# A change to a kernel

A Trainium2 kernel in Tile. Each change is traced through the code before it is run; then its result is given, and at the end why.

## The reference

~~~python
import numpy as np
import jax
import jax.numpy as jnp
def _softmax(x, axis=-1):
    return jax.nn.softmax(x, axis=axis)
def _gelu(x):
    return jax.nn.gelu(x, approximate=True)
def _silu(x):
    return jax.nn.silu(x)
def _sigmoid(x):
    return jax.nn.sigmoid(x)
def _layernorm(x, axis=-1, eps=1e-5):
    m = jnp.mean(x, axis=axis, keepdims=True)
    v = jnp.var(x, axis=axis, keepdims=True)
    return (x - m) / jnp.sqrt(v + eps)
def _scatter_add(tgt, idx, src, axis=0):
    return tgt.at[idx].add(src)
def _segment_sum(src, seg, n):
    return jax.ops.segment_sum(src, seg, n)
kernel_name = 'mk_conv_preact_d2_conv_nchw384_e232f1'
def setup_inputs(seed: int = 0):
    np.random.seed(seed)
    _w = jnp.asarray
    def _rec_inputs():
        import jax
        import jax.numpy as jnp
        _gk = jax.random.key(seed)
        x = -0.0001538 + 1 * jax.random.normal(jax.random.fold_in(_gk, 1), (16, 384, 32, 32), jnp.float32)
        return x
    x = _rec_inputs()
    def _L0_conv_setup():
        import jax, jax.numpy as jnp
        import numpy as np
        B, C, H, W = (16, 384, 32, 32)
        NUM_HEADS = 8
        HEAD_DIM = C // NUM_HEADS
        SCALE = HEAD_DIM ** (-0.5)
        key = jax.random.key(seed)
        k0, k1, k2, k3 = jax.random.split(key, 4)
        s = 0.02
        return {'x': jax.random.normal(k0, (B, C, H, W), dtype=jnp.float32), 'w_qkv': jax.random.normal(k1, (3 * C, C), dtype=jnp.float32) * s, 'w_proj': jax.random.normal(k2, (C, C), dtype=jnp.float32) * s, 'b_proj': jax.random.normal(k3, (C,), dtype=jnp.float32) * s}
    _L0_conv_all = _L0_conv_setup()
    _L0_conv_in = {k: v for k, v in _L0_conv_all.items() if k in ('w_qkv', 'w_proj', 'b_proj', )}
    del _L0_conv_all
    def _L1_conv_setup():
        import jax, jax.numpy as jnp
        import numpy as np
        STRIDE = 1
        PAD = 3
        def _dwconv(x, w, stride, pad):
            C = x.shape[1]
            return jax.lax.conv_general_dilated(x, w, window_strides=(stride, stride), padding=[(pad, pad), (pad, pad)], dimension_numbers=('NCHW', 'OIHW', 'NCHW'), feature_group_count=C)
        key = jax.random.key(seed)
        k1, k2 = jax.random.split(key)
        x = jax.random.normal(k1, (16, 384, 64, 64), dtype=jnp.float32)
        k_sz = 7
        fan_out = 1 * k_sz * k_sz
        std = np.sqrt(2.0 / fan_out).astype(np.float32)
        weight = jax.random.normal(k2, (384, 1, k_sz, k_sz), dtype=jnp.float32) * std
        return {'x': x, 'weight': weight}
    _L1_conv_all = _L1_conv_setup()
    _L1_conv_in = {k: v for k, v in _L1_conv_all.items() if k in ('weight', )}
    del _L1_conv_all
    return {
        "x": x,
        "L0_conv_w_qkv": _L0_conv_in["w_qkv"],
        "L0_conv_w_proj": _L0_conv_in["w_proj"],
        "L0_conv_b_proj": _L0_conv_in["b_proj"],
        "L1_conv_weight": _L1_conv_in["weight"],
    }
def reference(x, L0_conv_w_qkv, L0_conv_w_proj, L0_conv_b_proj, L1_conv_weight):
    import jax
    import jax.numpy as jnp
    def _L0_conv_ref(x, w_qkv, w_proj, b_proj):
        import jax, jax.numpy as jnp
        import numpy as np
        B, C, H, W = (16, 384, 32, 32)
        NUM_HEADS = 8
        HEAD_DIM = C // NUM_HEADS
        SCALE = HEAD_DIM ** (-0.5)
        b, c, h, w = x.shape
        n = h * w
        xt = x.reshape(b, c, n).transpose(0, 2, 1)
        qkv = jnp.einsum('bnc,oc->bno', xt, w_qkv)
        qkv = qkv.reshape(b, n, 3, NUM_HEADS, HEAD_DIM).transpose(2, 0, 3, 1, 4)
        q, k, v = (qkv[0], qkv[1], qkv[2])
        attn = jnp.einsum('bhnd,bhmd->bhnm', q, k) * SCALE
        attn = jax.nn.softmax(attn, axis=-1)
        out = jnp.einsum('bhnm,bhmd->bhnd', attn, v)
        out = out.transpose(0, 2, 1, 3).reshape(b, n, c)
        out = jnp.einsum('bnc,oc->bno', out, w_proj) + b_proj
        return out.transpose(0, 2, 1).reshape(b, c, h, w)
    def _L1_conv_ref(x, weight):
        import jax, jax.numpy as jnp
        import numpy as np
        STRIDE = 1
        PAD = 3
        def _dwconv(x, w, stride, pad):
            C = x.shape[1]
            return jax.lax.conv_general_dilated(x, w, window_strides=(stride, stride), padding=[(pad, pad), (pad, pad)], dimension_numbers=('NCHW', 'OIHW', 'NCHW'), feature_group_count=C)
        w_sym = (weight + jnp.rot90(weight, k=1, axes=(2, 3)) + jnp.rot90(weight, k=2, axes=(2, 3)) + jnp.rot90(weight, k=3, axes=(2, 3))) * 0.25
        return _dwconv(x, w_sym, STRIDE, PAD)
    def _gn(v, G=32, eps=1e-5):
        B_, C_, H_, W_ = v.shape
        g = v.reshape(B_, G, C_ // G, H_, W_)
        m = jnp.mean(g, axis=(2, 3, 4), keepdims=True)
        s = jnp.var(g, axis=(2, 3, 4), keepdims=True)
        return ((g - m) / jnp.sqrt(s + eps)).reshape(v.shape)
    def _ln_c(v, eps=1e-6):
        m = jnp.mean(v, axis=1, keepdims=True)
        s = jnp.var(v, axis=1, keepdims=True)
        return (v - m) / jnp.sqrt(s + eps)
    def _ln_t(v, eps=1e-5):
        m = jnp.mean(v, axis=-1, keepdims=True)
        s = jnp.var(v, axis=-1, keepdims=True)
        return (v - m) / jnp.sqrt(s + eps)
    def _to_tokens(v):
        B_, C_, H_, W_ = v.shape
        return v.reshape(B_, C_, H_ * W_).transpose(0, 2, 1)
    def _from_tokens(t, like):
        B_, C_, H_, W_ = like.shape
        return t.transpose(0, 2, 1).reshape(B_, C_, H_, W_)
    x = x + _L0_conv_ref(_gn(x), L0_conv_w_qkv, L0_conv_w_proj, L0_conv_b_proj)
    x = x + _L1_conv_ref(_gn(x), L1_conv_weight)
    return x
~~~

## The kernel

This version passes the check below.

~~~python
import heapq
from collections import deque
from contextlib import ExitStack
import concourse.bass as bass
import concourse.tile as tile
from concourse import mybir
from concourse.masks import make_identity
from concourse._compat import with_exitstack
F32 = mybir.dt.float32
I32 = mybir.dt.int32
AF = mybir.ActivationFunctionType
ALU = mybir.AluOpType
AX = mybir.AxisListType
P = 128
HEADS = 8
GROUPS = 32
EPS = 1e-5
SUM_LOW, SUM_HIGH = 1e-20, 1e20
def head_rows(C):
    D = C // HEADS
    rows = []
    for t in range(3):
        for j in range(2):
            rows += [(2 * t + j) * D + d for d in range(D)]
            rows += [(6 + j) * D + 16 * t + d for d in range(16)]
    return rows
@with_exitstack
def kernel_body(
    ctx: ExitStack,
    tc: tile.TileContext,
    x: bass.AP,
    w_qk_t: bass.AP,
    w_v_t: bass.AP,
    w_proj_t: bass.AP,
    b_proj: bass.AP,
    w_conv: bass.AP,
    out: bass.AP,
):
    nc = tc.nc
    B, C, H, W = x.shape
    N = H * W
    NK = C // P
    D = C // HEADS
    NP = HEADS // 2
    NT = N // P
    HALF = N // 2
    KS = w_conv.shape[2]
    PAD = KS // 2
    SCALE = D ** (-0.5)
    U = NP * B
    PER = C // GROUPS
    SC = 2 * N // P
    VW = HEADS * (D + 1) + 64 - (D + 1)
    TAPS = sorted(
        ((i - PAD, j - PAD) for i in range(KS) for j in range(KS)), key=lambda t: t != (0, 0)
    )
    consts = ctx.enter_context(tc.tile_pool(name="consts", bufs=1))
    again = consts.tile([1, 1], I32, name="again")
    wsym = consts.tile([P, NK, KS, KS], F32, name="wsym")
    with tc.tile_pool(name="wcpool", bufs=1) as wcpool:
        wc = wcpool.tile([P, NK, KS, KS], F32, name="wc")
        nc.gpsimd.dma_start(
            wc.rearrange("p k i j -> p k (i j)"),
            w_conv.rearrange("(k p) o i j -> p k (o i j)", p=P),
        )
        w90 = wcpool.tile([P, NK, KS, KS], F32, name="w90")
        nc.vector.tensor_tensor(
            w90, wc, wc[:, :, :, ::-1].rearrange("p k a b -> p k b a"), ALU.add
        )
        nc.vector.tensor_tensor(wc, w90, w90[:, :, ::-1, ::-1], ALU.add)
        nc.vector.tensor_scalar(wsym, wc, 0.25, None, ALU.mult)
    def run(general):
        tag = "g" if general else "f"
        with ExitStack() as stack:
            if not general:
                stack.enter_context(tc.manual_schedule())
            def pool(name, bufs, **kw):
                return stack.enter_context(tc.tile_pool(name=f"{name}_{tag}", bufs=bufs, **kw))
            wpool = pool("wpool", 1)
            xpool = pool("xpool", 1)
            rpool = pool("rpool", 6)
            npool = pool("npool", 6)
            qkpool = pool("qkpool", 5)
            epool = pool("epool", 6)
            opool = pool("opool", 6)
            tpool = pool("tpool", 2)
            small = pool("small", 2)
            ddram = pool("ddram", 3, space=bass.MemoryType.DRAM)
            ps_s = pool("ps_s", 3, space=bass.MemoryType.PSUM)
            ps_o = pool("ps_o", 2, space=bass.MemoryType.PSUM)
            def psum(name):
                return ps_s.tile([P, 2, HALF], F32, tag="s", name=name)
            xns, x1s, qks, os_, accs, es, xn1s = {}, {}, {}, {}, {}, {}, {}
            def flat(t):
                return t.rearrange("p h n -> p (h n)")
            def halves(t):
                return t.rearrange("p (h n) -> p h n", h=2)
            def load_x(b):
                xns[b] = xpool.tile([P, NK, N], F32, tag="x", name=f"x_{b}")
                for k in range(NK):
                    nc.sync.dma_start(
                        xns[b][:, k, :], x[b, k * P : (k + 1) * P].rearrange("p h w -> p (h w)")
                    )
            load_x(0)
            wqk = wpool.tile([P, NK, 2, NK, P], F32, name="wqk")
            nc.sync.dma_start(
                wqk.rearrange("p k s t c -> p k (s t c)"), w_qk_t.rearrange("(k p) c -> p k c", p=P)
            )
            wv = wpool.tile([P, NK, C], F32, name="wv")
            nc.sync.dma_start(wv, w_v_t.rearrange("(k p) c -> p k c", p=P))
            wp = wpool.tile([P, NK, C], F32, name="wp")
            nc.sync.dma_start(wp, w_proj_t.rearrange("(k p) c -> p k c", p=P))
            bp = wpool.tile([P, NK], F32, name="bp")
            with nc.allow_non_contiguous_dma(reason="one small vector"):
                nc.sync.dma_start(bp, b_proj.rearrange("(k p) -> p k", p=P))
            mhalf = wpool.tile([GROUPS, 1], F32, name="mhalf")
            nc.gpsimd.memset(mhalf, -0.5)
            sums = wpool.tile([P, U, SC], F32, name="sums")
            vs = []
            for i in range(2):
                t = wpool.tile([P, NT, VW], F32, name=f"v_{i}")
                nc.gpsimd.memset(t, 1.0)
                vs.append(t)
            ident = wpool.tile([P, P], F32, name="ident")
            make_identity(nc, ident)
            class Stats:
                def __init__(self, name):
                    self.name = name
                    self.bs = small.tile([P, NK, 12], F32, tag="bs", name=f"bs_{name}")
                def channels(self, src, k):
                    for h in range(2):
                        nc.vector.bn_stats(
                            self.bs[:, k, 6 * h : 6 * h + 6], src[:, h * HALF : (h + 1) * HALF]
                        )
                def gather(self):
                    ch_d = ddram.tile([C, 12], F32, tag="ch", name=f"ch_{self.name}")
                    nc.gpsimd.dma_start(ch_d.rearrange("(k p) s -> p k s", p=P), self.bs)
                    self.gs = small.tile([GROUPS, PER * 12], F32, tag="gs", name=f"gs_{self.name}")
                    nc.gpsimd.dma_start(self.gs, ch_d.rearrange("(g e) s -> g (e s)", e=PER))
                def groups(self):
                    mv = small.tile([GROUPS, 2], F32, tag="mv", name=f"mv_{self.name}")
                    nc.vector.bn_aggr(mv, self.gs)
                    ve = small.tile([GROUPS, 1], F32, tag="ve", name=f"ve_{self.name}")
                    nc.gpsimd.tensor_scalar(ve, mv[:, 1:2], EPS, None, ALU.add)
                    af = small.tile([GROUPS, 2], F32, tag="af", name=f"af_{self.name}")
                    nc.gpsimd.tensor_tensor(af[:, 0:1], ve, mhalf, ALU.pow)
                    nc.gpsimd.tensor_tensor(af[:, 1:2], mv[:, 0:1], af[:, 0:1], ALU.mult)
                    nc.gpsimd.tensor_scalar(af[:, 1:2], af[:, 1:2], -1.0, None, ALU.mult)
                    gr_d = ddram.tile([GROUPS, PER, 2], F32, tag="gr", name=f"gr_{self.name}")
                    nc.gpsimd.dma_start(
                        gr_d, af.unsqueeze(1).to_broadcast([GROUPS, PER, 2])
                    )
                    self.sc = small.tile([P, NK, 2], F32, tag="sc", name=f"sc_{self.name}")
                    nc.gpsimd.dma_start(
                        self.sc, gr_d.rearrange("g e s -> (g e) s").rearrange("(k p) s -> p k s", p=P)
                    )
                def apply(self, dst, src, k):
                    nc.scalar.activation(
                        dst,
                        src,
                        AF.Identity,
                        bias=self.sc[:, k, 1:2],
                        scale=self.sc[:, k, 0:1],
                    )
                def apply_aside(self, dst, src, k):
                    nc.gpsimd.tensor_scalar(
                        dst, src, self.sc[:, k, 0:1], self.sc[:, k, 1:2], ALU.mult, ALU.add
                    )
            def qk_step(b, t, s):
                u = NP * b + t
                if s == 0:
                    qks[u] = qkpool.tile([P, 2, N], F32, tag="qk", name=f"qk_{u}")
                ps = psum(f"ps_qk_{u}_{s}")
                for k in range(NK):
                    for h in range(2):
                        nc.tensor.matmul(
                            ps[:, h, :],
                            lhsT=wqk[:, k, s, t, :],
                            rhs=xns[b][:, k, h * HALF : (h + 1) * HALF],
                            start=(k == 0),
                            stop=(k == NK - 1),
                        )
                nc.scalar.copy(halves(qks[u][:, s, :]), ps)
            def qk_rest(b):
                u = NP * b + NK
                qks[u] = qkpool.tile([P, 2, N], F32, tag="qk", name=f"qk_{u}")
                for t in range(NK):
                    for j in range(2):
                        r = 64 * j
                        nc.sync.dma_start(
                            qks[u][r + 16 * t : r + 16 * t + 16],
                            qks[NP * b + t][r + D : r + 64],
                        )
            def v_step(b, t2):
                ps = psum(f"ps_v_{b}_{t2}")
                for j in range(2):
                    t = 2 * t2 + j
                    for k in range(NK):
                        nc.tensor.matmul(
                            ps[:, j, 0:C],
                            lhsT=xns[b][:, k, t * P : (t + 1) * P],
                            rhs=wv[:, k, :],
                            start=(k == 0),
                            stop=(k == NK - 1),
                        )
                for j in range(2):
                    dst = vs[b % 2][:, 2 * t2 + j, 0 : HEADS * (D + 1)]
                    nc.scalar.copy(
                        dst.rearrange("p (h d) -> p h d", d=D + 1)[:, :, 0:D],
                        ps[:, j, 0:C].rearrange("p (h d) -> p h d", d=D),
                    )
            def v_of(u, i, j):
                b, p = divmod(u, NP)
                c = (2 * p + j) * (D + 1)
                return vs[b % 2][:, i, c : c + 64]
            def s_step(n):
                u, h, i = n // (2 * NT), n // NT % 2, n % NT
                ps = psum(f"ps_s_{n}")
                for j in range(2):
                    r = slice(64 * j, 64 * j + D)
                    nc.tensor.matmul(
                        ps[:, j, :],
                        lhsT=qks[u][r, 1, i * P : (i + 1) * P],
                        rhs=qks[u][r, 0, h * HALF : (h + 1) * HALF],
                        start=True,
                        stop=True,
                    )
                es[n] = epool.tile([P, 2, HALF], F32, tag="e", name=f"e_{n}")
                nc.scalar.activation(es[n], ps, AF.Exp, scale=SCALE)
            def av_step(n):
                u, h, i = n // (2 * NT), n // NT % 2, n % NT
                if i == 0:
                    accs[u, h] = ps_o.tile([P, HALF], F32, tag="acc", name=f"acc_{u}_{h}")
                e = es.pop(n)
                for j in range(2):
                    nc.tensor.matmul(
                        accs[u, h][64 * j : 64 * j + 64, :],
                        lhsT=v_of(u, i, j),
                        rhs=e[:, j, :],
                        start=(i == 0),
                        stop=(i == NT - 1),
                    )
            def take(u, h):
                if h == 0:
                    os_[u] = opool.tile([P, N], F32, tag="o", name=f"o_{u}")
                nc.scalar.copy(os_[u][:, h * HALF : (h + 1) * HALF], accs.pop((u, h)))
            def sums_out(u):
                sum_d = ddram.tile([2, N], F32, tag="sum", name=f"sum_{u}")
                for j in range(2):
                    r = 64 * j + D
                    nc.sync.dma_start(sum_d[j : j + 1, :], os_[u][r : r + 1, :])
                nc.sync.dma_start(sums[:, u, :], sum_d.rearrange("j (p c) -> (j p) c", c=SC))
            invs = {}
            def invert(u):
                rec = small.tile([P, SC], F32, tag="rec", name=f"rec_{u}")
                nc.vector.reciprocal(rec, sums[:, u, :])
                inv_d = ddram.tile([2, N], F32, tag="inv", name=f"inv_{u}")
                nc.sync.dma_start(inv_d.rearrange("j (p c) -> (j p) c", c=SC), rec)
                invs[u] = tpool.tile([P, N], F32, tag="t", name=f"inv_{u}")
                for j in range(2):
                    nc.sync.dma_start(
                        invs[u][64 * j : 64 * j + 64, :], inv_d[j : j + 1, :].to_broadcast([64, N])
                    )
            def divide(u):
                b, p = divmod(u, NP)
                nc.vector.tensor_tensor(os_[u], os_[u], invs.pop(u), ALU.mult)
                if p == NP - 1:
                    for t in range(NK):
                        for j in range(2):
                            r = 64 * j
                            nc.sync.dma_start(
                                os_[NP * b + t][r + D : r + 64, :],
                                os_[u][r + 16 * t : r + 16 * t + 16, :],
                            )
            def proj_step(b, o):
                ps = psum(f"ps_proj_{b}_{o}")
                for t in range(NK):
                    for h in range(2):
                        nc.tensor.matmul(
                            ps[:, h, :],
                            lhsT=wp[:, t, o * P : (o + 1) * P],
                            rhs=os_[NP * b + t][:, h * HALF : (h + 1) * HALF],
                            start=(t == 0),
                            stop=(t == NK - 1),
                        )
                x1s[b, o] = rpool.tile([P, N], F32, tag="x1", name=f"x1_{b}_{o}")
                nc.scalar.activation(halves(x1s[b, o]), ps, AF.Identity, bias=bp[:, o : o + 1])
                nc.gpsimd.dma_start(
                    x1s[b, o],
                    x[b, o * P : (o + 1) * P].rearrange("p h w -> p (h w)"),
                    accum_op=ALU.add,
                )
            def region(d):
                return slice(max(0, -d), H - max(0, d)), slice(max(0, d), H - max(0, -d))
            def conv_begin(st, b, k):
                xn1s[b, k] = npool.tile([P, N], F32, tag="xn1", name=f"xn1_{b}_{k}")
                st.apply_aside(xn1s[b, k], x1s[b, k], k)
            def conv_tap(b, k, dy, dx):
                (oy, iy), (ox, ix) = region(dy), region(dx)
                acc = x1s[b, k].rearrange("p (h w) -> p h w", w=W)[:, oy, ox]
                nc.vector.scalar_tensor_tensor(
                    acc,
                    xn1s[b, k].rearrange("p (h w) -> p h w", w=W)[:, iy, ix],
                    wsym[:, k, dy + PAD, dx + PAD : dx + PAD + 1],
                    acc,
                    ALU.mult,
                    ALU.add,
                )
            def conv_end(b, k):
                nc.gpsimd.dma_start(
                    out[b, k * P : (k + 1) * P].rearrange("p h w -> p (h w)"), x1s.pop((b, k))
                )
            DM = 2 * N // P
            diags = []
            def diagonal(k, n):
                if n % DM == 0:
                    diags.append(flat(qkpool.tile([P, 2, N], F32, tag="qk", name=f"diag_{n}")))
                dy, dx = TAPS[n]
                nc.scalar.mul(
                    diags[-1][:, n % DM * P : (n % DM + 1) * P],
                    ident,
                    wsym[:, k, dy + PAD, dx + PAD : dx + PAD + 1],
                )
            def conv_on_pe(b, k):
                HH = H // 2
                ps = psum(f"ps_conv_{b}_{k}")
                img = xn1s[b, k].rearrange("p (h w) -> p h w", w=W)
                for h in range(2):
                    for n, (dy, dx) in enumerate(TAPS):
                        _, (ox, ix) = region(dy), region(dx)
                        lo = max(h * HH, -dy)
                        hi = min((h + 1) * HH, H - dy)
                        nc.tensor.matmul(
                            ps[:, h, :].rearrange("p (y x) -> p y x", x=W)[
                                :, lo - h * HH : hi - h * HH, ox
                            ],
                            lhsT=diags[n // DM][:, n % DM * P : (n % DM + 1) * P],
                            rhs=img[:, lo + dy : hi + dy, ix],
                            start=(n == 0),
                            stop=(n == len(TAPS) - 1),
                        )
                nc.vector.tensor_tensor(halves(x1s[b, k]), ps, halves(x1s[b, k]), ALU.add)
                conv_end(b, k)
            def exact_step(u, i):
                if i == 0:
                    os_[u] = opool.tile([P, N], F32, tag="o", name=f"o_{u}")
                for j in range(2):
                    r = slice(64 * j, 64 * j + D)
                    ps = psum(f"ps_s_{u}_{i}_{j}")
                    for k in range(2):
                        nc.tensor.matmul(
                            ps[:, k, :],
                            lhsT=qks[u][r, 0, i * P : (i + 1) * P],
                            rhs=qks[u][r, 1, k * HALF : (k + 1) * HALF],
                            start=True,
                            stop=True,
                        )
                    mx = small.tile([P, 1], F32, tag="mx", name=f"mx_{u}_{i}_{j}")
                    nc.vector.tensor_reduce(mx, ps, AX.XY, ALU.max)
                    nc.vector.tensor_scalar(mx, mx, -SCALE, None, ALU.mult)
                    e = epool.tile([P, 2, HALF], F32, tag="e", name=f"e_{u}_{i}_{j}")
                    nc.scalar.activation(e, ps, AF.Exp, bias=mx, scale=SCALE)
                    pt = psum(f"ps_t_{u}_{i}_{j}")
                    for k in range(NT):
                        c = slice(k * P, (k + 1) * P)
                        nc.tensor.transpose(flat(pt)[:, c], flat(e)[:, c], ident)
                    et = epool.tile([P, 2, HALF], F32, tag="e", name=f"et_{u}_{i}_{j}")
                    nc.vector.tensor_copy(et, pt)
                    pa = psum(f"ps_a_{u}_{i}_{j}")
                    rows = slice(64 * j, 64 * j + 64)
                    for k in range(NT):
                        nc.tensor.matmul(
                            pa[rows, 0, 0:P],
                            lhsT=v_of(u, k, j),
                            rhs=flat(et)[:, k * P : (k + 1) * P],
                            start=(k == 0),
                            stop=(k == NT - 1),
                        )
                    nc.scalar.copy(os_[u][rows, i * P : (i + 1) * P], pa[rows, 0, 0:P])
            if general:
                for b in range(B):
                    if b:
                        load_x(b)
                    st = Stats(f"x_{b}")
                    for k in range(NK):
                        st.channels(xns[b][:, k, :], k)
                    st.gather()
                    st.groups()
                    for k in range(NK):
                        st.apply(xns[b][:, k, :], xns[b][:, k, :], k)
                    for t in range(NK):
                        for s in range(2):
                            qk_step(b, t, s)
                    qk_rest(b)
                    for t2 in range(NT // 2):
                        v_step(b, t2)
                    for u in range(NP * b, NP * b + NP):
                        for i in range(NT):
                            exact_step(u, i)
                        sums_out(u)
                        invert(u)
                        divide(u)
                    st = Stats(f"x1_{b}")
                    for o in range(NK):
                        proj_step(b, o)
                        st.channels(x1s[b, o], o)
                    st.gather()
                    st.groups()
                    for k in range(NK):
                        conv_begin(st, b, k)
                        for dy, dx in TAPS:
                            conv_tap(b, k, dy, dx)
                        conv_end(b, k)
                return
            US_STEP, US_TURN, US_QK, US_V, US_PROJ = 1.716, 0.353, 5.3, 4.0, 5.3
            clock, vclock = 0.0, 0.0
            later, count = [], 0
            chains, active = deque(), []
            NS = U * 2 * NT
            GS = 4
            PER_B = 2 * NT * NP
            def now():
                return max(clock, vclock)
            def after(wait, cost, f):
                nonlocal count
                count += 1
                heapq.heappush(later, (now() + wait, count, cost, f))
            def us_tap(dy, dx):
                return ((H - abs(dy)) * (W - abs(dx)) + (130 if len(active) > 1 else 270)) / 940
            def tap():
                while len(active) < NK and chains:
                    active.append([*chains.popleft(), 0])
                if not active:
                    return 0.0
                c = active.pop(0)
                b, k, n = c
                conv_tap(b, k, *TAPS[n])
                c[2] += 1
                took = us_tap(*TAPS[n])
                if c[2] < len(TAPS):
                    active.append(c)
                else:
                    conv_end(b, k)
                return took
            def catch_up(to):
                nonlocal vclock
                while vclock < to:
                    if later and later[0][0] <= vclock:
                        _, _, cost, f = heapq.heappop(later)
                        vclock += cost
                        f()
                        continue
                    took = tap()
                    if took:
                        vclock += took
                    else:
                        vclock = min([to] + [t[0] for t in later[:1]])
            chunks, proj = deque(), deque()
            ready = {}
            x1_stats = {}
            last = (B - 1, NK - 1)
            def issue(c):
                nonlocal clock
                kind, b, i = c
                if kind == "qk":
                    qk_step(b, *divmod(i, 2))
                    clock += US_QK
                elif kind == "rest":
                    qk_rest(b)
                else:
                    v_step(b, i)
                    clock += US_V
                    if i == NT // 2 - 1 and b + 1 < B:
                        begin_x(b + 1)
            def project(b):
                nonlocal clock
                for o in range(NK):
                    proj_step(b, o)
                    clock += US_PROJ
                    after(8.0, 1.3, lambda o=o: x1_part(b, o))
            def x1_part(b, k):
                if k == 0:
                    x1_stats[b] = Stats(f"x1_{b}")
                st = x1_stats[b]
                st.channels(x1s[b, k], k)
                if k == NK - 1:
                    st.gather()
                    after(7.0, 0.8, lambda: x1_groups(b, st))
            def x1_groups(b, st):
                st.groups()
                after(9.0, 0.0, lambda: x1_chains(b, st))
            def x1_chains(b, st):
                order = range(NK) if b != last[0] else range(NK - 1, -1, -1)
                for k in order:
                    conv_begin(st, b, k)
                if b == last[0]:
                    conv_on_pe(*last)
                after(
                    6.0, 0.0, lambda: chains.extend((b, k) for k in range(NK) if (b, k) != last)
                )
            def begin_x(b):
                load_x(b)
                after(10.0, 3.8, lambda: x_channels(b))
            def x_channels(b):
                st = Stats(f"x_{b}")
                for k in range(NK):
                    st.channels(xns[b][:, k, :], k)
                st.gather()
                after(12.0, 0.8, lambda: x_groups(b, st))
            def x_groups(b, st):
                st.groups()
                after(35.0, 0.0, lambda: x_apply(b, st))
            def x_apply(b, st):
                for k in range(NK):
                    st.apply(xns[b][:, k, :], xns[b][:, k, :], k)
                ready[b] = now() + 6.0
            def finish(u):
                sums_out(u)
                after(7.0, 0.3, lambda: finish2(u))
            def finish2(u):
                invert(u)
                after(9.5, 1.3, lambda: finish3(u))
            def finish3(u):
                b, p = divmod(u, NP)
                divide(u)
                if p == NP - 1:
                    proj.append((now() + 4.0, b))
            def queue(b):
                chunks.extend(("qk", b, i) for i in range(4))
                chunks.extend(("v", b, i) for i in range(2))
                chunks.extend(("qk", b, i) for i in range(4, 6))
                chunks.extend(("v", b, i) for i in range(2, 4))
                chunks.append(("rest", b, 0))
            st = Stats("x_0")
            for k in range(NK):
                st.channels(xns[0][:, k, :], k)
            st.gather()
            st.groups()
            for k in range(NK):
                st.apply(xns[0][:, k, :], xns[0][:, k, :], k)
            ready[0] = 0.0
            queue(0)
            while chunks:
                issue(chunks.popleft())
            vclock = clock
            credit = 0.0
            for n0 in range(0, NS, GS):
                b, r = divmod(n0, PER_B)
                if r == 0:
                    while chunks:
                        issue(chunks.popleft())
                    if b + 1 < B:
                        queue(b + 1)
                for n in range(n0, n0 + GS):
                    s_step(n)
                for n in range(n0, n0 + GS):
                    av_step(n)
                    u, h, i = n // (2 * NT), n // NT % 2, n % NT
                    if i == NT - 1:
                        take(u, h)
                        if h == 1:
                            finish(u)
                clock += GS * US_STEP + US_TURN
                credit = min(credit + 12.0 * GS / PER_B, 2.0)
                if proj and proj[0][0] <= clock:
                    project(proj.popleft()[1])
                elif credit >= 2:
                    while chunks and credit >= 1:
                        kind, cb, i = chunks[0]
                        first = {"qk": 2 * NT * (i // 2), "v": 0, "rest": 2 * NT * 3}[kind]
                        if ready.get(cb, 1e9) > clock or r + GS < first:
                            break
                        issue(chunks.popleft())
                        credit -= 1
                catch_up(clock)
                if b == last[0] and r >= PER_B // 4:
                    for n in range(len(TAPS)):
                        if n // 5 == (r - PER_B // 4) // GS:
                            diagonal(last[1], n)
            while later or proj or chains or active:
                if proj:
                    clock = max(clock, proj[0][0])
                    project(proj.popleft()[1])
                else:
                    clock = now() + 1.0
                catch_up(clock)
            lim = small.tile([P, 2], F32, tag="lim", name="lim")
            every = sums.rearrange("p u c -> p (u c)")
            nc.vector.tensor_reduce(lim[:, 0:1], every, AX.X, ALU.max)
            nc.vector.tensor_reduce(lim[:, 1:2], every, AX.X, ALU.min)
            nc.vector.tensor_scalar(lim[:, 0:1], lim[:, 0:1], SUM_HIGH, None, ALU.is_le)
            nc.vector.tensor_scalar(lim[:, 1:2], lim[:, 1:2], SUM_LOW, None, ALU.is_ge)
            ones = small.tile([P, 1], F32, tag="ones", name="ones")
            nc.vector.memset(ones, 1.0)
            ps = psum("ps_again")
            nc.tensor.matmul(ps[0:1, 0, 0:2], lhsT=ones, rhs=lim, start=True, stop=True)
            good = small.tile([1, 1], F32, tag="good", name="good")
            nc.vector.tensor_reduce(good, ps[0:1, 0, 0:2], AX.X, ALU.add)
            nc.vector.tensor_scalar(again, good, -1.0, 2.0 * P, ALU.mult, ALU.add)
    run(False)
    redo = nc.values_load(again[0:1, 0:1], min_val=0, max_val=2 * P)
    with tc.If(redo > 0):
        run(True)
def kernel(x, L0_conv_w_qkv, L0_conv_w_proj, L0_conv_b_proj, L1_conv_weight):
    import numpy as np
    import concourse.bacc as bacc
    from concourse.bass_utils import run_bass_kernel_spmd
    C = x.shape[1]
    rows = np.array(head_rows(C))
    w_qkv = np.asarray(L0_conv_w_qkv)
    arrays = {
        "x": np.ascontiguousarray(x),
        "w_qk_t": np.ascontiguousarray(w_qkv[np.concatenate([rows, C + rows])].T),
        "w_v_t": np.ascontiguousarray(w_qkv[2 * C :].T),
        "w_proj_t": np.ascontiguousarray(np.asarray(L0_conv_w_proj).T[rows]),
        "b_proj": np.ascontiguousarray(L0_conv_b_proj),
        "w_conv": np.ascontiguousarray(L1_conv_weight),
    }
    nc = bacc.Bacc("TRN2", target_bir_lowering=False, num_devices=1)
    args = [
        nc.dram_tensor(f"in_{name}", a.shape, mybir.dt.from_np(a.dtype), kind="ExternalInput").ap()
        for name, a in arrays.items()
    ]
    out = nc.dram_tensor("out", tuple(x.shape), F32, kind="ExternalOutput").ap()
    with tile.TileContext(nc) as tc:
        kernel_body(tc, *args, out)
    r = run_bass_kernel_spmd(nc, [{f"in_{name}": a for name, a in arrays.items()}], core_ids=[0])
    return r.results[0]["out"]
~~~

## The check

Each version is built for the chip and then run in the instruction-level simulator with its race detector on. The run must end, and the outputs must be finite and agree with the reference within bounds. A version can fail by a data race, a semaphore race, a deadlock, NaN or inf, wrong values, a read of memory that it has not written, or a refusal by the build. The simulator fills memory that was never written with NaN and refuses most reads of bytes that still belong to an earlier tile. Tile gives a tile its slot at its first write; tiles of one tag take their slots in the order in which the code first writes them, while other ready work may be reordered; a deadlock over slots is found when the kernel is built.

## Change 1, to the kernel above

~~~diff
--- before.py
+++ after.py
@@ -86,11 +86,15 @@
             tpool = pool("tpool", 2)
             small = pool("small", 2)
             ddram = pool("ddram", 3, space=bass.MemoryType.DRAM)
+            dconv = pool("dconv", 1, space=bass.MemoryType.DRAM)
             ps_s = pool("ps_s", 3, space=bass.MemoryType.PSUM)
             ps_o = pool("ps_o", 2, space=bass.MemoryType.PSUM)
             def psum(name):
                 return ps_s.tile([P, 2, HALF], F32, tag="s", name=name)
             xns, x1s, qks, os_, accs, es, xn1s = {}, {}, {}, {}, {}, {}, {}
+            xds, shs, pss, mats = {}, {}, {}, {}
+            PE_K = [NK - 1, NK - 2]
+            PE_TILES = [(b, k) for b in (B - 2, B - 1) for k in PE_K]
             def flat(t):
                 return t.rearrange("p h n -> p (h n)")
             def halves(t):
@@ -123,6 +127,8 @@
                 vs.append(t)
             ident = wpool.tile([P, P], F32, name="ident")
             make_identity(nc, ident)
+            eye = wpool.tile([P, P // 4], F32, name="eye")
+            wsh = wpool.tile([P, 2, 4, 2, KS], F32, name="wsh")
             class Stats:
                 def __init__(self, name):
                     self.name = name
@@ -154,17 +160,18 @@
                     nc.gpsimd.dma_start(
                         self.sc, gr_d.rearrange("g e s -> (g e) s").rearrange("(k p) s -> p k s", p=P)
                     )
-                def apply(self, dst, src, k):
+                def apply(self, dst, src, k, engine=None):
+                    if engine is not None:
+                        engine.tensor_scalar(
+                            dst, src, self.sc[:, k, 0:1], self.sc[:, k, 1:2], ALU.mult, ALU.add
+                        )
+                        return
                     nc.scalar.activation(
                         dst,
                         src,
                         AF.Identity,
                         bias=self.sc[:, k, 1:2],
                         scale=self.sc[:, k, 0:1],
-                    )
-                def apply_aside(self, dst, src, k):
-                    nc.gpsimd.tensor_scalar(
-                        dst, src, self.sc[:, k, 0:1], self.sc[:, k, 1:2], ALU.mult, ALU.add
                     )
             def qk_step(b, t, s):
                 u = NP * b + t
@@ -290,13 +297,13 @@
                     x[b, o * P : (o + 1) * P].rearrange("p h w -> p (h w)"),
                     accum_op=ALU.add,
                 )
-            def region(d):
-                return slice(max(0, -d), H - max(0, d)), slice(max(0, d), H - max(0, -d))
-            def conv_begin(st, b, k):
+            def region(*ds):
+                return [(slice(max(0, -d), H - max(0, d)), slice(max(0, d), H - max(0, -d))) for d in ds]
+            def conv_begin(st, b, k, engine):
                 xn1s[b, k] = npool.tile([P, N], F32, tag="xn1", name=f"xn1_{b}_{k}")
-                st.apply_aside(xn1s[b, k], x1s[b, k], k)
+                st.apply(xn1s[b, k], x1s[b, k], k, engine)
             def conv_tap(b, k, dy, dx):
-                (oy, iy), (ox, ix) = region(dy), region(dx)
+                (oy, iy), (ox, ix) = region(dy, dx)
                 acc = x1s[b, k].rearrange("p (h w) -> p h w", w=W)[:, oy, ox]
                 nc.vector.scalar_tensor_tensor(
                     acc,
@@ -310,36 +317,96 @@
                 nc.gpsimd.dma_start(
                     out[b, k * P : (k + 1) * P].rearrange("p h w -> p (h w)"), x1s.pop((b, k))
                 )
-            DM = 2 * N // P
-            diags = []
-            def diagonal(k, n):
-                if n % DM == 0:
-                    diags.append(flat(qkpool.tile([P, 2, N], F32, tag="qk", name=f"diag_{n}")))
-                dy, dx = TAPS[n]
-                nc.scalar.mul(
-                    diags[-1][:, n % DM * P : (n % DM + 1) * P],
-                    ident,
-                    wsym[:, k, dy + PAD, dx + PAD : dx + PAD + 1],
+            SH, CH = 4, P // 4
+            ROWS = H // 2 + 4
+            XROWS = H + 2 * PAD + 1
+            XW = XROWS * W
+            def conv_prepare():
+                w_d = dconv.tile([C, 2 * SH * KS], F32, tag="w", name="w_d")
+                zero = tpool.tile([P, N], F32, tag="t", name="zero")[:, 0 : SH * W]
+                nc.gpsimd.memset(zero, 0.0)
+                w_rows = w_d.rearrange("(k p) t -> p k t", p=P)
+                with nc.allow_non_contiguous_dma(reason="small, once"):
+                    nc.gpsimd.dma_start(
+                        w_rows[:, :, 0 : KS * KS], wsym.rearrange("p k i j -> p k (i j)")
+                    )
+                    nc.gpsimd.dma_start(
+                        w_rows[:, :, KS * KS :],
+                        zero[:, 0 : NK * KS].rearrange("p (k t) -> p k t", k=NK),
+                    )
+                    for n, k in enumerate(PE_K):
+                        for q in range(2 * SH):
+                            nc.gpsimd.dma_start(
+                                wsh[CH * (q % SH) : CH * (q % SH + 1), n, :, q // SH, :],
+                                bass.AP(
+                                    w_d.tensor,
+                                    w_d.offset + (k * P * 2 * SH + q) * KS,
+                                    [[2 * SH * KS, CH], [CH * 2 * SH * KS, SH], [1, KS]],
+                                ),
+                            )
+                for bk in PE_TILES:
+                    xds[bk] = dconv.tile([P, XW], F32, tag=f"x_{len(xds)}", name=f"xd_{len(xds)}")
+                    nc.gpsimd.dma_start(xds[bk][:, 0 : PAD * W], zero[:, 0 : PAD * W])
+                    nc.gpsimd.dma_start(xds[bk][:, (PAD + H) * W :], zero)
+                for q in range(SH):
+                    src = ident[:, CH * q : CH * (q + 1)]
+                    if q == 0:
+                        nc.gpsimd.tensor_copy(eye, src)
+                    else:
+                        nc.gpsimd.tensor_tensor(eye, eye, src, ALU.add)
+            def conv_matrices(n, dst):
+                dst = dst[:, 0 : SH * 2 * KS * CH].rearrange("p (i t c) -> p i t c", i=SH, c=CH)
+                for i in range(SH):
+                    nc.vector.tensor_tensor(
+                        dst[:, i],
+                        eye.unsqueeze(1).to_broadcast([P, 2 * KS, CH]),
+                        wsh[:, n, i].rearrange("p b d -> p (b d)").unsqueeze(2).to_broadcast(
+                            [P, 2 * KS, CH]
+                        ),
+                        ALU.mult,
+                    )
+                mats[PE_K[n]] = dst
+            def conv_store(b, k):
+                nc.sync.dma_start(xds[b, k][:, PAD * W : (PAD + H) * W], xn1s[b, k])
+            def conv_load(b, k, h, a):
+                t = qkpool.tile([P, 2, N], F32, tag="qk", name=f"sh_{b}_{k}_{h}_{a}")
+                xd = xds[b, k]
+                for q in range(SH):
+                    nc.sync.dma_start(
+                        t[CH * q : CH * (q + 1), :, 0 : ROWS * W],
+                        bass.AP(
+                            xd.tensor,
+                            xd.offset + 2 * a * CH * XW + (h * H // 2 + q) * W,
+                            [[XW, CH], [CH * XW, 2], [1, ROWS * W]],
+                        ),
+                    )
+                shs[b, k, h, a] = t
+            def conv_on_pe(b, k, h):
+                if h == 0:
+                    pss[b, k] = psum(f"ps_conv_{b}_{k}")
+                order = sorted(
+                    ((d0, dx) for d0 in range(2) for dx in range(-PAD, PAD + 1)),
+                    key=lambda t: t[1] != 0,
                 )
-            def conv_on_pe(b, k):
-                HH = H // 2
-                ps = psum(f"ps_conv_{b}_{k}")
-                img = xn1s[b, k].rearrange("p (h w) -> p h w", w=W)
-                for h in range(2):
-                    for n, (dy, dx) in enumerate(TAPS):
-                        _, (ox, ix) = region(dy), region(dx)
-                        lo = max(h * HH, -dy)
-                        hi = min((h + 1) * HH, H - dy)
+                for n, (d0, dx) in enumerate(order):
+                    _, (ox, ix) = region(0, dx)
+                    for i in range(SH):
+                        src = shs[b, k, h, i // 2][:, i % 2, 0 : ROWS * W]
                         nc.tensor.matmul(
-                            ps[:, h, :].rearrange("p (y x) -> p y x", x=W)[
-                                :, lo - h * HH : hi - h * HH, ox
+                            pss[b, k][CH * i : CH * (i + 1), h, :].rearrange(
+                                "p (y x) -> p y x", x=W
+                            )[:, :, ox],
+                            lhsT=mats[k][:, i, d0 * KS + dx + PAD, :],
+                            rhs=src.rearrange("p (y x) -> p y x", x=W)[
+                                :, SH * d0 : SH * d0 + H // 2, ix
                             ],
-                            lhsT=diags[n // DM][:, n % DM * P : (n % DM + 1) * P],
-                            rhs=img[:, lo + dy : hi + dy, ix],
                             start=(n == 0),
-                            stop=(n == len(TAPS) - 1),
-                        )
-                nc.vector.tensor_tensor(halves(x1s[b, k]), ps, halves(x1s[b, k]), ALU.add)
+                            stop=(n == len(order) - 1),
+                        )
+            def conv_on_pe_end(b, k):
+                nc.vector.tensor_tensor(
+                    halves(x1s[b, k]), pss.pop((b, k)), halves(x1s[b, k]), ALU.add
+                )
                 conv_end(b, k)
             def exact_step(u, i):
                 if i == 0:
@@ -407,7 +474,7 @@
                     st.gather()
                     st.groups()
                     for k in range(NK):
-                        conv_begin(st, b, k)
+                        conv_begin(st, b, k, nc.gpsimd)
                         for dy, dx in TAPS:
                             conv_tap(b, k, dy, dx)
                         conv_end(b, k)
@@ -458,7 +525,7 @@
             chunks, proj = deque(), deque()
             ready = {}
             x1_stats = {}
-            last = (B - 1, NK - 1)
+            pe_conv, pe_loads = deque(), deque((bk, h, a) for bk in PE_TILES for h in range(2) for a in range(2))
             def issue(c):
                 nonlocal clock
                 kind, b, i = c
@@ -490,13 +557,17 @@
                 st.groups()
                 after(9.0, 0.0, lambda: x1_chains(b, st))
             def x1_chains(b, st):
-                order = range(NK) if b != last[0] else range(NK - 1, -1, -1)
-                for k in order:
-                    conv_begin(st, b, k)
-                if b == last[0]:
-                    conv_on_pe(*last)
+                on_pe = [t for t in PE_TILES if t[0] == b]
+                for k in range(NK - 1, -1, -1):
+                    tail = b == B - 1
+                    conv_begin(st, b, k, (nc.vector, nc.gpsimd, None)[k] if tail else nc.gpsimd)
+                    if (b, k) in on_pe:
+                        conv_store(b, k)
+                        pe_conv.append((b, k))
                 after(
-                    6.0, 0.0, lambda: chains.extend((b, k) for k in range(NK) if (b, k) != last)
+                    1.0 if b == B - 1 else 6.0,
+                    0.0,
+                    lambda: chains.extend((b, k) for k in range(NK) if (b, k) not in on_pe),
                 )
             def begin_x(b):
                 load_x(b)
@@ -543,6 +614,38 @@
             while chunks:
                 issue(chunks.popleft())
             vclock = clock
+            def check_sums():
+                lim = small.tile([P, 2], F32, tag="lim", name="lim")
+                every = sums.rearrange("p u c -> p (u c)")
+                nc.vector.tensor_reduce(lim[:, 0:1], every, AX.X, ALU.max)
+                nc.vector.tensor_reduce(lim[:, 1:2], every, AX.X, ALU.min)
+                nc.vector.tensor_scalar(lim[:, 0:1], lim[:, 0:1], SUM_HIGH, None, ALU.is_le)
+                nc.vector.tensor_scalar(lim[:, 1:2], lim[:, 1:2], SUM_LOW, None, ALU.is_ge)
+                ones = small.tile([P, 1], F32, tag="ones", name="ones")
+                nc.vector.memset(ones, 1.0)
+                ps = psum("ps_again")
+                nc.tensor.matmul(ps[0:1, 0, 0:2], lhsT=ones, rhs=lim, start=True, stop=True)
+                good = small.tile([1, 1], F32, tag="good", name="good")
+                nc.vector.tensor_reduce(good, ps[0:1, 0, 0:2], AX.X, ALU.add)
+                nc.vector.tensor_scalar(again, good, -1.0, 2.0 * P, ALU.mult, ALU.add)
+            def flat2(t):
+                return t.rearrange("p a n -> p (a n)")
+            def loads(n):
+                while n and pe_loads and pe_loads[0][0] in xn1s:
+                    (b, k), h, a = pe_loads.popleft()
+                    conv_load(b, k, h, a)
+                    n -= 1
+            def tile_on_pe():
+                nonlocal clock
+                b, k = pe_conv.popleft()
+                for h in range(2):
+                    while (b, k, h, 1) not in shs:
+                        loads(1)
+                    conv_on_pe(b, k, h)
+                    clock += 12.5
+                    loads(2)
+                    catch_up(clock)
+                after(1.0, 1.2, lambda: conv_on_pe_end(b, k))
             credit = 0.0
             for n0 in range(0, NS, GS):
                 b, r = divmod(n0, PER_B)
@@ -573,30 +676,29 @@
                         issue(chunks.popleft())
                         credit -= 1
                 catch_up(clock)
-                if b == last[0] and r >= PER_B // 4:
-                    for n in range(len(TAPS)):
-                        if n // 5 == (r - PER_B // 4) // GS:
-                            diagonal(last[1], n)
-            while later or proj or chains or active:
+                if b == 1 and r == 0:
+                    conv_prepare()
+                if b == B - 1:
+                    if r == 4 * GS:
+                        conv_matrices(0, flat2(xpool.tile([P, NK, N], F32, tag="x", name="mat_0")))
+                    if r == 6 * GS:
+                        conv_matrices(1, flat2(qkpool.tile([P, 2, N], F32, tag="qk", name="mat_1")))
+                    if r in (10 * GS, 12 * GS, 14 * GS):
+                        loads(1)
+            clock += 20.0
+            catch_up(clock)
+            check_sums()
+            tile_on_pe()
+            while later or proj or chains or active or pe_conv:
                 if proj:
-                    clock = max(clock, proj[0][0])
                     project(proj.popleft()[1])
+                    clock += 2.0
+                elif pe_conv:
+                    tile_on_pe()
+                    continue
                 else:
                     clock = now() + 1.0
                 catch_up(clock)
-            lim = small.tile([P, 2], F32, tag="lim", name="lim")
-            every = sums.rearrange("p u c -> p (u c)")
-            nc.vector.tensor_reduce(lim[:, 0:1], every, AX.X, ALU.max)
-            nc.vector.tensor_reduce(lim[:, 1:2], every, AX.X, ALU.min)
-            nc.vector.tensor_scalar(lim[:, 0:1], lim[:, 0:1], SUM_HIGH, None, ALU.is_le)
-            nc.vector.tensor_scalar(lim[:, 1:2], lim[:, 1:2], SUM_LOW, None, ALU.is_ge)
-            ones = small.tile([P, 1], F32, tag="ones", name="ones")
-            nc.vector.memset(ones, 1.0)
-            ps = psum("ps_again")
-            nc.tensor.matmul(ps[0:1, 0, 0:2], lhsT=ones, rhs=lim, start=True, stop=True)
-            good = small.tile([1, 1], F32, tag="good", name="good")
-            nc.vector.tensor_reduce(good, ps[0:1, 0, 0:2], AX.X, ALU.add)
-            nc.vector.tensor_scalar(again, good, -1.0, 2.0 * P, ALU.mult, ALU.add)
     run(False)
     redo = nc.values_load(again[0:1, 0:1], min_val=0, max_val=2 * P)
     with tc.If(redo > 0):
~~~

### Trace

1. The diff in order.
- `dconv`: a DRAM pool, bufs 1. Dictionaries `xds, shs, pss, mats`; `PE_TILES` = (14,2), (14,1), (15,2), (15,1).
- `eye` [128,32] and `wsh` [128,2,4,2,7] in `wpool`.
- `apply` takes an engine; `apply_aside` goes; `region` returns a list.
- The diagonal convolution is replaced by `conv_prepare`, `conv_matrices`, `conv_store`, `conv_load`, `conv_on_pe`, `conv_on_pe_end`. These touch tags `t`, `x`, `qk`, `s` and DRAM tags `w`, `x_0..3`.
- `x1_chains` changes its order, its engines and the tiles sent to PE.
- `check_sums` moves ahead of the tail; the tail loop gains `tile_on_pe`.

2. SBUF space per partition, with 32-byte padding.
- `consts` 32+608 = 640.
- `wpool` 9216+4608+4608+32+32+4096+26048+512+128+448 = 49728.
- `xpool` 12288. `rpool`, `npool`, `epool`, `opool` are 24576 each, 98304 together.
- `qkpool` 40960, `tpool` 8192.
- `small`: 160+576+32·4+64+32·3 = 1024, twice 2048.
- Total 212160. The Trainium skill's SBUF page gives about 208 KiB usable, about 212,800. That leaves about 650 bytes. The general run swaps three small tags for `mx` and stays below. It fits.

3. Who writes `w_d` before it is read? It has 2·4·7 = 56 columns. One DMA writes 0:49 from `wsym`, another writes 49:56 from `zero[:, 0:21]`. `zero` is memset over its 128 columns. Each hand-built read starts at `(k * P * 2 * SH + q) * KS`, with strides 56 over 32 channels and 1792 over 4 blocks, then 7 elements. For k=2, q=7 the last element is (2·128+127)·56+49+6, the last of `w_d`. So `wsh[32*d1+c, n, i, d0, dx]` is filter row 4·d0+d1 of channel 32i+c, and row 7 is zero. The eight q values cover four partition blocks times two d0, so all of `wsh` is written. The reads name `w_d.tensor`, the tensor the writes name, so the dependency exists.

4. Can `zero` starve tag `t` (2 slots)? It is written at b=1, r=0. An inverse lives from `invert` to `divide`, 9.5 units later, while units u are at least about 29 apart. At most one is live, so a slot is available.

5. `xds` has 39·32 = 1248 columns. Zero fills 0:96 and 1120:1248 (128 wide, equal to `zero`); `conv_store` fills 96:1120. `conv_load` reads 640 elements from `(h*16+q)*32`. At h=0, q=0 that is 0:640; at h=1, q=3 it is 608:1248, the exact end. No unwritten byte is read.

6. Is the mapping right? Row y of a load is image row 16h+q+y−3. The matmul takes rows 4·d0 to 4·d0+16, so dy = 4·d0+q−3, and `wsh` holds that same row. For q=3, d0=1, dy would be 4, with zero weight. Partition 32q+c, middle index m, holds channel (2a+m)·32+c; block i reads `i // 2` and `i % 2`, which is channel 32i+c. `eye` is the sum of four identity slices, one at c in every block, so the product sums over q within a channel. Column slices come from `region(0, dx)` and the weight index is dx+3. The values are those of the seven-by-seven filter.

7. PSUM flags: `order` puts (0,0) and (1,0) first, so the `start` matmul covers all 32 columns of 16 rows. Blocks i write partitions 32i to 32i+31. Do four open groups in one bank clear each other? The skill's PSUM page says `first_mm` clears only the bank in the quadrants written, and each block owns one quadrant. Operands use all 128 rows, hence one row tile. Each half h is one 2 KiB bank. The fault does not arise.

8. Matrices: 4·14·32 = 1792 columns. `mat_0` takes the 3072-column x tile. All b=15 chunks are issued before r=0, and `begin_x` stops at B, so its last readers precede r=16. `mat_1` needs 1792 of 2048. DVE reads two SBUF operands at partition 0, both valid.

9. Tag `qk`, 5 slots, in batch 15. Units 60 to 63 hold four; `mat_1` at r=24 takes the fifth. Loads at r=40, 48, 56 take the slots of 60, 61 and 62, whose last scores are at r=12, 28 and 44. Afterwards `tile_on_pe` for (14,2), h=0 uses loads 1 and 2; then load 4 takes 63's slot and load 5 takes load 1's. At h=1 loads 3 and 4 are used, then 6 and 7 are made. A middle trip, (14,1), h=0: 5 and 6 are used, 8 follows, and 9 only if (15,2) is in `xn1s`. The last tile needs 13 to 16, with `pe_loads` empty after 16. Live loads never exceed four beside `mat_1`. Can `while (b, k, h, 1) not in shs` spin? `pe_conv` gets a tile only after `conv_begin`, in the same order as `pe_loads`, so `loads(1)` advances.

10. Tag `s`, 3 slots: `pss` is held until `conv_on_pe_end`, queued 1.0 later. The next `tile_on_pe` advances 12.5 and drains it in its first `catch_up`, so at most two are held. Should `project(15)` come between, one is held and its three tiles share the other two, each read by an earlier ACT instruction. Slots come from a free pool, so no wait points forward.

11. Tag `x1`, 6 slots: `project(15)` needs three while (14,2), (14,1) and maybe (14,0) are held. Is batch 13 finished? Its chains start roughly 90 to 105 units into batch 14 (about 180 long) and need about 165 to 180, ending roughly 80 to 105 in batch 15. `project(15)` follows at 115 or later. `xn1` is freer, since PE tiles end at `conv_store`. The same timeline puts `x1_chains(14)` before r=40, so the unconditional `tile_on_pe()` finds `pe_conv` filled.

12. `check_sums` comes after `finish(63)`, whose `sums_out` is immediate; all 64 units are written. In the tail, k=0 uses DVE, k=1 gpsimd, k=2 ACT, all on SBUF operands. No name `last`, `DM` or `diags` remains. In the general run `eye`, `wsh` and `dconv` are unused and need no slot.

13. `conv_on_pe_end` reads one PSUM operand and adds in place to x1, after statistics and `conv_begin` have read it. `conv_store` and `conv_load` meet in DRAM on one queue. The skill's DMA page says a queue does not order such a pair, so a completion wait is needed; both name the same DRAM tensor, and the tracked dependency supplies it.

14. Weighing: no certain fault was found. The riskiest access is the hand-built read of `xd`, closed by `offset + 640 = 1248` and the writes covering all three column ranges. Residual risk lies in the SBUF margin of about 650 bytes and the slot timing of the tail. The forecast is a pass.

Verdict before the run: it passes the check (chance of passing: 82 in 100).

### Result

The version passed the check.

## Why change 1 passed

A near version produced NaN or inf:

~~~text
NonfiniteError: xd_2_961 has 34816 nan elements, 85%
~~~

From that version to this one:

~~~diff
--- before.py
+++ after.py
@@ -632,7 +632,8 @@
                 return t.rearrange("p a n -> p (a n)")
             def loads(n):
-                for _ in range(min(n, len(pe_loads))):
+                while n and pe_loads and pe_loads[0][0] in xn1s:
                     (b, k), h, a = pe_loads.popleft()
                     conv_load(b, k, h, a)
+                    n -= 1
             def tile_on_pe():
                 nonlocal clock
@@ -643,6 +644,5 @@
                     conv_on_pe(b, k, h)
                     clock += 12.5
-                    if pe_loads and pe_loads[0][0] in xn1s:
-                        loads(2)
+                    loads(2)
                     catch_up(clock)
                 after(1.0, 1.2, lambda: conv_on_pe_end(b, k))
~~~

The easiest place to break is the prefetch across a batch boundary. `pe_loads` lists all 16 loads in advance, but the image columns 96:1120 of an `xds` tile exist only after `conv_begin` and `conv_store`. The rule comes from the code: a load may be emitted only after the store it reads, since a read emitted earlier has no write to depend on.

After the three timed loads, tile (14,2) brings the count to 7. At (14,1), h=0, `loads(2)` starts with load 8, of (14,1), and next meets load 9, of (15,2). The line `while n and pe_loads and pe_loads[0][0] in xn1s:` tests each head, so load 9 waits for its key. That key is set in `conv_begin`, and `x1_chains` calls `conv_store` before any other load can be emitted.

The near version tested the head once, then popped two. Load 8 passed the test and load 9 went out untested. The message fits in size: a load's slice is 32·2·640 = 40960 elements. At h=0, q=0 its first 96 columns are the zero pad, so 32·2·544 = 34816 are unwritten, 85%. `xd_2` is the (15,2) tile. The message does not name the call; the one at (14,1), h=0 is likely.

On a chip. No chip run of this version is shown, and a pass in the simulator leaves that open.

The trace in hindsight. The forecast was right. Step 9 decided it: "8 follows, and 9 only if (15,2) is in `xn1s`" is exactly the load on which the near version failed. Step 5 proved the ranges, 0:96, 96:1120 and 1120:1248, but not the time of the store. Step 14 then ranked that range as the riskiest access, although the order of store and load was the more fragile point. No step of it fails. The result settles, for the build and the simulator, the two doubts left open in step 14: the SBUF total of 212160 bytes with its margin of about 650 bytes, and the slot timing of the tail. Steps 10 and 11 rest on the code's own cost estimates, not on measured times.

To carry over. When a change prefetches from a prebuilt list through DRAM, check before every pop that the store for that item has already been emitted. A guard on the first item does not cover a batch that crosses into the next tile.
